# A change to a kernel

A Trainium2 kernel in Tile. Each change is traced through the code before it is run; then its result is given, and at the end why.

## The inputs

The reference program's inputs, by name, type and shape:

~~~text
x: float32 [64, 128, 256]
ctx_1024: float32 [64, 128, 256]
mask_BxSxS2_ik1: int32 [64, 128, 128]
L0_attn_W_attn: float32 [256, 768]
L0_attn_b_attn: float32 [768]
L0_attn_W_proj: float32 [256, 256]
L0_attn_b_proj: float32 [256]
L0_attn_bias_table: float32 [32, 16]
L0_xattn_Wq: float32 [256, 256]
L0_xattn_Wk: float32 [256, 256]
L0_xattn_Wv: float32 [256, 256]
L0_xattn_Wo: float32 [256, 256]
L0_ffn_w_gate: float32 [704, 256]
L0_ffn_w_up: float32 [704, 256]
L0_ffn_w_down: float32 [256, 704]
~~~

## The kernel

This version passes the check below. Lines that stand in the diff are not repeated here, as marked.

~~~python
import math
from contextlib import ExitStack
import concourse.bass as bass
import concourse.tile as tile
from concourse import mybir
# ... lines 6 to 12 stand in the diff
AX = mybir.AxisListType
# ... lines 14 to 160 stand in the diff
        for b in range(GB):
# ... lines 162 to 358 stand in the diff
                    kn = min(P, FF - kt * P)
# ... lines 360 to 409 stand in the diff
    hot = np.zeros((NBUCKET + 1, 255), np.float32)
    for j in range(255):
        d = j - 127
        if d < 0:
            hot[NBUCKET, j] = 1.0
            continue
        b = d
        if d >= max_exact:
            b = max_exact + int(math.log(d / max_exact) / math.log(128 / max_exact) * (NBUCKET - max_exact))
        hot[min(b, NBUCKET - 1), j] = 1.0
    both = np.zeros((NBUCKET + 1, 2, 256), np.float32)
# ... lines 421 to 462 stand in the diff
        "w_up": i["L0_ffn_w_up"],
        "w_down": i["L0_ffn_w_down"],
    }
def kernel(**inputs):
    import numpy as _np
    import concourse.bacc as _bacc
    from concourse.bass_utils import run_bass_kernel_spmd as _run
    nc = _bacc.Bacc("TRN2", target_bir_lowering=False, num_devices=1)
    arrays, args = {}, []
    for name, a in _layout({k: _np.asarray(v) for k, v in inputs.items()}).items():
        a = _np.ascontiguousarray(a)
        arrays[f"in_{name}_dram"] = a
        args.append(nc.dram_tensor(f"in_{name}_dram", a.shape, mybir.dt.from_np(a.dtype), kind="ExternalInput").ap())
    args.append(nc.dram_tensor("out_0_dram", (NB, T, C), F32, kind="ExternalOutput").ap())
    with tile.TileContext(nc) as tc:
        kernel_body(tc, *args)
    r = _run(nc, [arrays], core_ids=[0])
    return r.results[0]["out_0_dram"]
~~~

## The check

Each version is built for the chip and then run in the instruction-level simulator with its race detector on. The run must end, and the outputs must be finite and agree with the reference within bounds. A version can fail by a data race, a semaphore race, a deadlock, NaN or inf, wrong values, a read of memory that it has not written, or a refusal by the build. The simulator fills memory that was never written with NaN and refuses most reads of bytes that still belong to an earlier tile. Tile gives a tile its slot at its first write; tiles of one tag take their slots in the order in which the code first writes them, while other ready work may be reordered; a deadlock over slots is found when the kernel is built.

## Change 1, to the kernel above

~~~diff
--- before.py
+++ after.py
@@ -6,7 +6,9 @@
 from concourse.masks import make_identity
 from concourse._compat import with_exitstack
 F32 = mybir.dt.float32
+F32R = mybir.dt.float32r
 BF16 = mybir.dt.bfloat16
+F16 = mybir.dt.float16
 I32 = mybir.dt.int32
 AF = mybir.ActivationFunctionType
 ALU = mybir.AluOpType
@@ -14,147 +16,109 @@
 P = 128
 NB, T, C = 64, 128, 256
 H, DK = 16, 16
-NHG, NHR = 4, 4
 NBUCKET = 32
 FF = 704
 QB = 16
 GB = 2
 GT = GB * T
+NG = NB // GB
+HB = 4
 NEG = -(2.0**100)
 EPS = 1e-5
 BELOW_ONE = 1.0 - 2.0**-24
 ROUND_C = 1.5 * 2.0**22
 EXP_BITS = 0x7F800000
+LIFT = 12.0 * math.log(2.0)
 WB = 88
 NKD = 6
+NROW = 6 * DK
+NST = 4
 @with_exitstack
 def kernel_body(
     ctx: ExitStack,
     tc: tile.TileContext,
     x, cx, mask, wq1, wk1, wv1, bq1, bk1, bv1, wp1, bp1, table, onehot, flip,
-    wq2, wk2, kone, wv2, wo2, w_gate, w_up, w_down, out,
+    wq2, wk2, wv2, wo2, w_gate, w_up, w_down, out,
 ):
     nc = tc.nc
     PSUM = bass.MemoryType.PSUM
+    DRAM = bass.MemoryType.DRAM
     const = ctx.enter_context(tc.tile_pool(name="const", bufs=1))
-    ps_mm = ctx.enter_context(tc.tile_pool(name="ps_mm", bufs=4, space=PSUM))
+    ps_mm = ctx.enter_context(tc.tile_pool(name="ps_mm", bufs=3, space=PSUM))
     ps_sc = ctx.enter_context(tc.tile_pool(name="ps_sc", bufs=4, space=PSUM))
+    ps_y = ctx.enter_context(tc.tile_pool(name="ps_y", bufs=1, space=PSUM))
+    io = ctx.enter_context(tc.tile_pool(name="io", bufs=2))
+    act = ctx.enter_context(tc.tile_pool(name="act", bufs=2))
+    att = ctx.enter_context(tc.tile_pool(name="att", bufs=2))
+    ff = ctx.enter_context(tc.tile_pool(name="ff", bufs=1))
+    small = ctx.enter_context(tc.tile_pool(name="small", bufs=4))
+    dram = ctx.enter_context(tc.tile_pool(name="dram", bufs=4, space=DRAM))
     def mm_tile(name):
         return ps_mm.tile([P, 512], F32, tag="mm", name=name)
     ident = const.tile([P, P], F32, name="ident")
     make_identity(nc, ident)
     ident_b = const.tile([P, P], BF16, name="ident_b")
     nc.vector.tensor_copy(ident_b, ident)
-    eps_t = const.tile([P, 1], F32, name="eps_t")
-    nc.vector.memset(eps_t, EPS)
-    def load_w(src, name):
-        t = const.tile([P, src.shape[0] // P, src.shape[1]], F32, name=name)
-        nc.sync.dma_start(t, src.rearrange("(c p) n -> p c n", p=P))
-        return t
-    def load_rows(src, name):
-        t = const.tile([P, src.shape[1]], F32, name=name)
+    ident_r = const.tile([P, P], F32R, name="ident_r")
+    nc.vector.tensor_copy(ident_r, ident)
+    mhalf = const.tile([P, GB], F32, name="mhalf")
+    nc.vector.memset(mhalf, -0.5)
+    def split(dst_h, dst_l, src):
+        nc.scalar.copy(dst_h, src)
+        nc.vector.tensor_tensor(dst_l, src, dst_h.bitcast(F32), ALU.subtract)
+    def load_w(src, name, scale=None):
+        st = ff.tile([P, 2, C], F32, tag="hf", bufs=2, name=f"{name}_st")
+        nc.sync.dma_start(st, src.rearrange("(c p) n -> p c n", p=P))
+        if scale is not None:
+            nc.vector.tensor_scalar(st, st, scale, None, ALU.mult)
+        w = const.tile([P, 2, 2, C], F32R, name=name)
+        split(w[:, 0], w[:, 1], st)
+        return w
+    def load_rows(pool, src, name, **kw):
+        t = pool.tile([P, src.shape[1]], F32, name=name, **kw)
         nc.sync.dma_start(t, src.to_broadcast([P, src.shape[1]]))
         return t
     def load_flat(src, name):
         t = const.tile(list(src.shape), F32, name=name)
         nc.sync.dma_start(t, src)
         return t
-    wk2_sb, wv2_sb = load_w(wk2, "wk2_sb"), load_w(wv2, "wv2_sb")
-    wq1_sb, wk1_sb, wv1_sb = load_w(wq1, "wq1_sb"), load_w(wk1, "wk1_sb"), load_w(wv1, "wv1_sb")
-    wp1_sb = load_w(wp1, "wp1_sb")
-    wq2_sb, wo2_sb = load_w(wq2, "wq2_sb"), load_w(wo2, "wo2_sb")
-    bq1_sb, bk1_sb, kone_sb = load_flat(bq1, "bq1_sb"), load_flat(bk1, "bk1_sb"), load_flat(kone, "kone_sb")
-    bv1_sb, bp1_sb = load_rows(bv1, "bv1_sb"), load_rows(bp1, "bp1_sb")
-    NPAD = 3
-    pads = []
-    for i in range(NPAD):
-        t = const.tile([P, NHG, P], F32, name=f"pad{i}")
-        nc.gpsimd.memset(t, 0.0)
-        pads.append(t)
-    def fp4(pool, dst, src, rows, n, tag, nm):
+    bq1_sb, bk1_sb = load_flat(bq1, "bq1_sb"), load_flat(bk1, "bk1_sb")
+    nc.vector.tensor_scalar(bq1_sb, bq1_sb, 1.0 / math.sqrt(DK), None, ALU.mult)
+    bias_q = const.tile([P, H, T], BF16, name="bias_q")
+    bias_k = const.tile([P, 2, H, T], F32R, name="bias_k")
+    wgu = const.tile([P, 2, 2, 2, FF], F32R, name="wgu")
+    wd = const.tile([P, 2, NKD, C], F32R, name="wd")
+    bvp = const.tile([P, C], F32, name="bvp")
+    qst, kst = [], []
+    for i in range(NST):
+        qst.append(const.tile([P, H, T], BF16, name=f"qst{i}"))
+        kst.append(const.tile([P, H, T], BF16, name=f"kst{i}"))
+        nc.gpsimd.memset(kst[i][NROW : NROW + 2], 1.0)
+    def fp4(dst, src, rows, n, nm, half=False, exact=False):
         nb = n // QB
-        amax = pool.tile([P, nb], F32, tag=f"{tag}_amax", name=f"amax_{nm}")[:rows]
-        rec = pool.tile([P, nb], F32, tag=f"{tag}_rec", name=f"rec_{nm}")[:rows]
-        xn = pool.tile([P, n], F32, tag=f"{tag}_xn", name=f"xn_{nm}")[:rows]
-        st = pool.tile([P, n], F32, tag=f"{tag}_st", name=f"st_{nm}")[:rows]
+        amax = small.tile([P, FF // QB], F32, tag="amax", bufs=2, name=f"amax_{nm}")[:rows, :nb]
+        rec = small.tile([P, FF // QB], F32, tag="rec", bufs=2, name=f"rec_{nm}")[:rows, :nb]
+        xn = ff.tile([P, FF], F32, tag="xn", name=f"xn_{nm}")[:rows, :n]
+        st = ff.tile([P, FF], F32, tag="st", name=f"st_{nm}")[:rows, :n]
+        f = 0.5 if half else 1.0
         def blk(ap):
             return ap.rearrange("p (b k) -> p b k", k=QB)
         def bcast(ap):
             return ap.unsqueeze(2).to_broadcast([rows, nb, QB])
         nc.vector.tensor_reduce(amax, blk(src), AX.X, ALU.max, apply_absolute_value=True)
-        nc.vector.tensor_scalar(amax, amax, 1.0 / 6.0, 1e-12, ALU.mult, ALU.max)
+        nc.vector.tensor_scalar(amax, amax, f / 6.0, 1e-12, ALU.mult, ALU.max)
         nc.vector.reciprocal(rec, amax)
-        nc.vector.tensor_tensor(blk(xn), blk(src), bcast(rec), ALU.mult)
-        nc.vector.tensor_scalar(xn, xn, BELOW_ONE, None, ALU.mult)
-        nc.vector.tensor_scalar(xn.bitcast(I32), xn.bitcast(I32), 1, None, ALU.bitwise_or)
+        if exact:
+            nc.vector.tensor_tensor(blk(xn), blk(src), bcast(rec), ALU.mult)
+            nc.vector.tensor_scalar(xn, xn, BELOW_ONE, None, ALU.mult)
+            nc.vector.tensor_scalar(xn.bitcast(I32), xn.bitcast(I32), 1, None, ALU.bitwise_or)
+        else:
+            nc.vector.scalar_tensor_tensor(blk(xn), blk(src), f * BELOW_ONE, bcast(rec), ALU.mult, ALU.mult)
         nc.vector.tensor_scalar(st.bitcast(I32), xn.bitcast(I32), EXP_BITS, None, ALU.bitwise_and)
         nc.vector.tensor_scalar(st, st, 1.0, ROUND_C, ALU.max, ALU.mult)
         nc.vector.tensor_tensor(xn, xn, st, ALU.add)
         nc.gpsimd.tensor_tensor(xn, xn, st, ALU.subtract)
         nc.gpsimd.tensor_tensor(blk(dst), blk(xn), bcast(amax), ALU.mult)
-    wgu = const.tile([P, 2, 2, FF], F32, name="wgu")
-    wd = const.tile([P, NKD, C], F32, name="wd")
-    bias_q = const.tile([P, NHR, NHG, T], F32, name="bias_q")
-    bias_k = const.tile([P, NHR, NHG, T], F32, name="bias_k")
-    with tc.tile_pool(name="bprep", bufs=1) as bp, tc.tile_pool(
-        name="bdram", bufs=1, space=bass.MemoryType.DRAM
-    ) as bd:
-        tab_sb = bp.tile([NBUCKET + 1, H], F32, name="tab_sb")
-        nc.scalar.dma_start(tab_sb, table)
-        oh_sb = bp.tile([NBUCKET + 1, 2, 256], F32, name="oh_sb")
-        nc.scalar.dma_start(oh_sb, onehot)
-        flip_sb = bp.tile([P, P], F32, name="flip_sb")
-        nc.scalar.dma_start(flip_sb, flip)
-        line = mm_tile("line")
-        nc.tensor.matmul(line[:H, :], tab_sb, oh_sb.rearrange("b o j -> b (o j)"), start=True, stop=True)
-        line_sb = bp.tile([H, 2, 256], F32, name="line_sb")
-        nc.vector.tensor_copy(line_sb.rearrange("h o j -> h (o j)"), line[:H, :])
-        line_d = bd.tile([H, 2, 256], F32, name="line_d")
-        nc.sync.dma_start(line_d, line_sb)
-        for o, dst in ((0, bias_q), (1, bias_k)):
-            rev = bp.tile([P, NHR, NHG, T], F32, name=f"rev{o}")
-            for r in range(NHR):
-                src = bass.AP(
-                    tensor=line_d.tensor,
-                    offset=line_d.offset + r * 512 + o * 256,
-                    ap=[[1, P], [NHR * 512, NHG], [1, T]],
-                )
-                nc.sync.dma_start(rev[:, r], src)
-            for r in range(NHR):
-                fp = mm_tile(f"fl{o}{r}")
-                nc.tensor.matmul(fp, flip_sb, rev[:, r].rearrange("p g t -> p (g t)"), start=True, stop=True)
-                nc.scalar.copy(dst[:, r].rearrange("p g t -> p (g t)"), fp)
-    with tc.tile_pool(name="wprep", bufs=1) as wpool:
-        for m, src in ((0, w_gate), (1, w_up)):
-            wn = wpool.tile([P, 8, C], F32, tag="wn", name=f"wn{m}")
-            wf = wn.rearrange("p a k -> p (a k)")
-            nc.scalar.dma_start(wn[:WB], src.rearrange("(a p) k -> p a k", p=WB))
-            fp4(wpool, wf[:WB], wf[:WB], WB, 8 * C, "w", f"w{m}")
-            for a in range(8):
-                tp = mm_tile(f"wt{m}{a}")
-                for k in range(2):
-                    nc.tensor.transpose(tp[:, k * P : k * P + WB], wn[:WB, a, k * P : (k + 1) * P], ident[:WB, :WB])
-                nc.scalar.copy(
-                    wgu[:, :, m, a * WB : (a + 1) * WB],
-                    tp[:, : 2 * P].rearrange("p (k n) -> p k n", k=2)[:, :, :WB],
-                )
-        wn = wpool.tile([P, 2, FF], F32, tag="wn", name="wnd")
-        wf = wn.rearrange("p a k -> p (a k)")
-        nc.scalar.dma_start(wn, w_down.rearrange("(a p) k -> p a k", p=P))
-        fp4(wpool, wf, wf, P, 2 * FF, "w", "wd")
-        for kt in range(NKD):
-            kn = min(P, FF - kt * P)
-            tp = mm_tile(f"wdt{kt}")
-            for a in range(2):
-                nc.tensor.transpose(tp[:kn, a * P : (a + 1) * P], wn[:, a, kt * P : kt * P + kn], ident)
-            nc.scalar.copy(wd[:kn, kt, :], tp[:kn, :C])
-    io = ctx.enter_context(tc.tile_pool(name="io", bufs=2))
-    act = ctx.enter_context(tc.tile_pool(name="act", bufs=2))
-    qk = ctx.enter_context(tc.tile_pool(name="qk", bufs=3))
-    att = ctx.enter_context(tc.tile_pool(name="att", bufs=2))
-    ff = ctx.enter_context(tc.tile_pool(name="ff", bufs=2))
-    small = ctx.enter_context(tc.tile_pool(name="small", bufs=4))
-    n_pad = [0]
     def layernorm(src, nm):
         st = small.tile([P, GB, 6], F32, tag="bn", name=f"bn_{nm}")
         mv = small.tile([P, GB, 2], F32, tag="mv", name=f"mv_{nm}")
@@ -162,197 +126,288 @@
             nc.vector.bn_stats(st[:, b], src[:, b])
             nc.vector.bn_aggr(mv[:, b], st[:, b])
         rs = small.tile([P, GB], F32, tag="rs", name=f"rs_{nm}")
-        nc.scalar.activation(rs, mv[:, :, 1], AF.Sqrt, bias=eps_t)
-        nc.vector.reciprocal(rs, rs)
-        xn = act.tile([P, GB, C], F32, tag="xn", name=f"ln_{nm}")
-        for b in range(GB):
-            nc.vector.tensor_scalar(
-                xn[:, b], src[:, b], mv[:, b, 0:1], rs[:, b : b + 1], ALU.subtract, ALU.mult
+        nc.vector.tensor_scalar(rs, mv[:, :, 1], EPS, None, ALU.add)
+        nc.gpsimd.tensor_tensor(rs, rs, mhalf, ALU.pow)
+        ln = act.tile([P, GB, C], F32, tag="ln", name=f"ln_{nm}")
+        for b in range(GB):
+            nc.vector.tensor_scalar(ln[:, b], src[:, b], mv[:, b, 0:1], rs[:, b : b + 1], ALU.subtract, ALU.mult)
+        return ln
+    def transposed(src, nm):
+        tp = mm_tile(f"tp_{nm}").rearrange("p (c t) -> p c t", c=2)
+        for b in range(GB):
+            for c in range(2):
+                nc.tensor.transpose(tp[:, c, b * T : (b + 1) * T], src[:, b, c * P : (c + 1) * P], ident)
+        dst = act.tile([P, 2, 2, GT], F32R, tag="xT", name=f"xT_{nm}")
+        split(dst[:, 0], dst[:, 1], tp)
+        return dst
+    def dense(dst, lhs, rhs, nk=2):
+        n = 0
+        for i in range(nk):
+            for a, b in ((0, 0), (0, 1), (1, 0)):
+                nc.tensor.matmul(dst, lhs(a, i), rhs(b, i), start=(n == 0), stop=(n == 3 * nk - 1))
+                n += 1
+    def heads_t(srcT, w, nm, bias=None):
+        pp = mm_tile(f"pp_{nm}").rearrange("p (b t k) -> p b t k", b=GB, t=2)
+        for t in range(2):
+            dense(
+                pp[:, :, t],
+                lambda a, i: w[:, a, i, t * P : (t + 1) * P],
+                lambda a, i: srcT[:, a, i].rearrange("p (b k) -> p b k", b=GB),
             )
-        return xn
-    def transposed(src, tag, nm):
-        dst = act.tile([P, 2, GT], F32, tag=tag, name=f"tr_{nm}")
-        for c in range(2):
-            tp = mm_tile(f"tp_{nm}_{c}")
-            for b in range(GB):
-                nc.tensor.transpose(tp[:, b * T : (b + 1) * T], src[:, b, c * P : (c + 1) * P], ident)
-            nc.scalar.copy(dst[:, c], tp[:, :GT])
+        parts = act.tile([P, GB, 3, 2, T], BF16, tag="parts", name=f"parts_{nm}")
+        rest = act.tile([P, GB, 2, T], F32, tag="rest", bufs=1, name=f"rest_{nm}")
+        hi, mi, lo = (parts[:, :, a].rearrange("p b t k -> p b (t k)") for a in range(3))
+        rest_f = rest.rearrange("p b t k -> p b (t k)")
+        if bias is None:
+            pf = pp.rearrange("p b t k -> p b (t k)")
+            nc.scalar.copy(hi, pf)
+            nc.vector.tensor_tensor(rest_f, pf, hi, ALU.subtract)
+        else:
+            for t in range(2):
+                nc.scalar.activation(parts[:, :, 0, t], pp[:, :, t], AF.Identity, bias=bias[:, t : t + 1])
+                nc.vector.scalar_tensor_tensor(
+                    rest[:, :, t], pp[:, :, t], bias[:, t : t + 1], parts[:, :, 0, t], ALU.add, ALU.subtract
+                )
+        nc.scalar.copy(mi, rest_f)
+        nc.gpsimd.tensor_tensor(lo, rest_f, mi, ALU.subtract)
+        dd = dram.tile([GB, 3, C, T], BF16, tag="dd", name=f"dd_{nm}", bufs=8)
+        for b in range(GB):
+            nc.sync.dma_start(
+                dd[b].rearrange("a (t p) k -> p (a t) k", p=P), parts[:, b].rearrange("p a t k -> p (a t) k")
+            )
+        return dd
+    def values(srcT, w, nm):
+        dst = act.tile([P, GB, H, 3 * DK + 1], BF16, tag="v", bufs=3, name=f"v_{nm}")
+        nc.gpsimd.memset(dst[:, :, :, 3 * DK :], 1.0)
+        for b in range(GB):
+            vp = mm_tile(f"vp_{nm}_{b}")[:, :C]
+            dense(vp, lambda a, i: srcT[:, a, i, b * T : (b + 1) * T], lambda a, i: w[:, a, i])
+            v3 = vp.rearrange("p (h d) -> p h d", d=DK)
+            lo, hi, mi = (dst[:, b, :, i * DK : (i + 1) * DK] for i in range(3))
+            rest = act.tile([P, H, DK], F32, tag="vrest", bufs=1, name=f"vrest_{nm}_{b}")
+            nc.scalar.copy(hi, v3)
+            nc.vector.tensor_tensor(rest, v3, hi, ALU.subtract)
+            nc.scalar.copy(mi, rest)
+            nc.gpsimd.tensor_tensor(lo, rest, mi, ALU.subtract)
         return dst
-    def heads_t(srcT, w, tag, nm, bias=None, scale=None):
-        dst = qk.tile([P, NHG, GT], F32, tag=tag, name=f"{tag}_{nm}")
-        for g in range(NHG):
-            pp = mm_tile(f"pp_{tag}_{nm}_{g}")[:, :GT]
-            for c in range(2):
-                nc.tensor.matmul(pp, w[:, c, g * P : (g + 1) * P], srcT[:, c], start=(c == 0), stop=(c == 1))
-            if bias is None:
-                nc.scalar.mul(dst[:, g], pp, scale)
-            elif scale is None:
-                nc.scalar.activation(dst[:, g], pp, AF.Identity, bias=bias[:, g : g + 1])
-            else:
-                nc.vector.tensor_scalar(dst[:, g], pp, bias[:, g : g + 1], scale, ALU.add, ALU.mult)
-        return dst
-    def values(srcT, w, nm, bias=None):
-        dst = qk.tile([P, GB, H, DK + 1], F32, tag="v", name=f"v_{nm}")
-        nc.gpsimd.memset(dst[:, :, :, DK : DK + 1], 1.0)
-        for b in range(GB):
-            vp = mm_tile(f"vp_{nm}_{b}")
-            for c in range(2):
-                nc.tensor.matmul(vp[:, :C], srcT[:, c, b * T : (b + 1) * T], w[:, c], start=(c == 0), stop=(c == 1))
-            v3 = vp[:, :C].rearrange("p (h d) -> p h d", d=DK)
-            if bias is None:
-                nc.scalar.copy(dst[:, b, :, :DK], v3)
-            else:
-                nc.vector.tensor_tensor(
-                    dst[:, b, :, :DK], v3, bias.rearrange("p (h d) -> p h d", d=DK), ALU.add
+    class Attention:
+        def __init__(self, b, dq, dk, v, w, resid, nm, nmask=None):
+            self.b, self.v, self.nm, self.nmask, self.w, self.resid = b, v, nm, nmask, w, resid
+            self.dq, self.dk = dq[b], dk[b]
+        def load(self, slot):
+            self.q, self.k = qst[slot % NST], kst[slot % NST]
+            qd = self.dq.rearrange("a (d h) k -> (a d) (h k)", h=H)
+            kd = self.dk.rearrange("a (d h) k -> (a d) (h k)", h=H)
+            row = 0
+            for n in (3, 2, 1):
+                nc.sync.dma_start(self.q[row : row + n * DK].rearrange("r h k -> r (h k)"), qd[: n * DK])
+                row += n * DK
+            row = 0
+            for a in (0, 0, 0, 1, 1, 2):
+                nc.sync.dma_start(
+                    self.k[row : row + DK].rearrange("r h k -> r (h k)"), kd[a * DK : (a + 1) * DK]
                 )
-        return dst
-    def scores(lhs, rhs, b, nm, nmask=None, transposed_out=False, rhs_local=False):
-        cols = slice(b * T, (b + 1) * T)
-        banks = [ps_sc.tile([P, NHG, T], F32, tag="sc", name=f"sc_{nm}_{r}") for r in range(NHR)]
-        for g in range(NHG):
-            for r in range(NHR):
-                rows = slice(32 * r, 32 * r + 32)
-                nc.tensor.matmul(
-                    banks[r][:, g],
-                    lhs[rows, g, cols],
-                    rhs[rows, g, :] if rhs_local else rhs[rows, g, cols],
-                    start=(nmask is None or g == 0),
-                    stop=(nmask is None),
-                    skip_group_check=nmask is not None,
-                )
-        if nmask is not None:
-            for r in range(NHR):
-                m, i4 = nmask[:, b], ident_b
-                l, rr = (m, i4) if transposed_out else (i4, m)
-                nc.tensor.matmul(
-                    banks[r],
-                    l,
-                    rr.unsqueeze(1).to_broadcast([P, NHG, T]),
-                    start=False,
-                    stop=True,
-                    skip_group_check=True,
-                )
-        return banks
-    class Attention:
-        def __init__(self, b, qT, kT, v, w, resid, dst, nm, nmask=None):
-            self.b, self.qT, self.kT, self.v, self.nm, self.nmask = b, qT, kT, v, nm, nmask
-            self.w, self.resid, self.dst = w, resid, dst
+                row += DK
         def maxima(self):
-            self.pad = pads[n_pad[0] % NPAD]
-            n_pad[0] += 1
-            banks = scores(self.qT, self.kT, self.b, f"{self.nm}a", self.nmask)
-            for r in range(NHR):
-                src = banks[r]
+            nm = self.nm
+            neg = small.tile([P, H], F32, tag="neg", bufs=2, name=f"neg_{nm}")
+            for g in range(H // HB):
+                bank = ps_sc.tile([P, HB, T], F32, tag="sc", name=f"sa_{nm}_{g}")
+                if self.nmask is not None:
+                    nc.tensor.matmul(
+                        bank,
+                        ident_b,
+                        self.nmask[:, self.b].unsqueeze(1).to_broadcast([P, HB, T]),
+                        start=True, stop=False, skip_group_check=True,
+                    )
+                for r in range(HB):
+                    h = g * HB + r
+                    nc.tensor.matmul(
+                        bank[:, r],
+                        self.q[:NROW, h],
+                        self.k[:NROW, h],
+                        start=(self.nmask is None),
+                        stop=True, skip_group_check=True,
+                    )
                 if self.nmask is None:
-                    src = att.tile([P, NHG, T], F32, tag="sb", name=f"sb_{self.nm}_{r}")
-                    nc.vector.tensor_tensor(src, banks[r], bias_q[:, r], ALU.add)
-                nc.vector.tensor_reduce(self.pad[:, :, 32 * r : 32 * r + 1], src, AX.X, ALU.max, negate=True)
+                    for r in range(HB):
+                        h = g * HB + r
+                        junk = att.tile([P, T], BF16, tag="junk", name=f"junk_{nm}_{h}")
+                        nc.vector.tensor_tensor_reduce(
+                            junk, bank[:, r], bias_q[:, h], op0=ALU.add, op1=ALU.max,
+                            scale=1.0, scalar=NEG, accum_out=neg[:, h : h + 1],
+                        )
+                else:
+                    nc.vector.tensor_reduce(neg[:, g * HB : (g + 1) * HB], bank, AX.X, ALU.max)
+            two = small.tile([P, 2, H], BF16, tag="two", bufs=2, name=f"two_{nm}")
+            nc.vector.tensor_scalar(neg, neg, -1.0, LIFT, ALU.mult, ALU.add)
+            nc.vector.tensor_copy(two[:, 0], neg)
+            nc.vector.tensor_tensor(two[:, 1], neg, two[:, 0], ALU.subtract)
+            tp = mm_tile(f"tm_{nm}").bitcast(BF16)[: 2 * H, :P]
+            nc.tensor.transpose(tp, two.rearrange("p a h -> p (a h)"), ident_b)
+            twoT = small.tile([2 * H, P], BF16, tag="twoT", bufs=2, name=f"twoT_{nm}")
+            nc.scalar.copy(twoT, tp)
+            dm = dram.tile([2 * H, T], BF16, tag="dm", name=f"dm_{nm}")
+            nc.sync.dma_start(dm, twoT)
+            nc.sync.dma_start(
+                self.q[NROW : NROW + 2].rearrange("r h k -> r (h k)"),
+                dm.rearrange("(a h) k -> a (h k)", a=2),
+            )
         def exps(self):
-            pt = mm_tile(f"pt_{self.nm}")
-            for g in range(NHG):
-                nc.tensor.transpose(pt[:, g * T : (g + 1) * T], self.pad[:, g], ident)
-            qa = att.tile([P, NHG, T], F32, tag="qa", name=f"qa_{self.nm}")
-            nc.vector.tensor_tensor(
-                qa,
-                pt.rearrange("p (g t) -> p g t", g=NHG),
-                self.qT[:, :, self.b * T : (self.b + 1) * T],
-                ALU.add,
-            )
-            banks = scores(self.kT, qa, self.b, f"{self.nm}b", self.nmask, transposed_out=True, rhs_local=True)
-            self.pr = att.tile([P, NHR, NHG, T], F32, tag="pr", name=f"pr_{self.nm}")
-            for r in range(NHR):
-                src = banks[r]
+            nm = self.nm
+            self.y = ps_y.tile([P, H, DK + 1], F32, tag="y", name=f"yp_{nm}")
+            for g in range(H // HB):
+                bank = ps_sc.tile([P, HB, T], F32, tag="sc", name=f"sb_{nm}_{g}")
+                hs = slice(g * HB, (g + 1) * HB)
                 if self.nmask is None:
-                    src = self.pr[:, r]
-                    nc.vector.tensor_tensor(src, banks[r], bias_k[:, r], ALU.add)
-                nc.scalar.activation(self.pr[:, r], src, AF.Exp)
+                    for a in range(2):
+                        nc.tensor.matmul(
+                            bank, ident_r, bias_k[:, a, hs], start=(a == 0), stop=False, skip_group_check=True
+                        )
+                else:
+                    nc.tensor.matmul(
+                        bank,
+                        self.nmask[:, self.b],
+                        ident_b.unsqueeze(1).to_broadcast([P, HB, T]),
+                        start=True, stop=False, skip_group_check=True,
+                    )
+                for r in range(HB):
+                    h = g * HB + r
+                    nc.tensor.matmul(
+                        bank[:, r], self.k[: NROW + 2, h], self.q[: NROW + 2, h],
+                        start=False, stop=True, skip_group_check=True,
+                    )
+                pr = att.tile([P, HB, T], F32, tag="pr", name=f"pr_{nm}_{g}")
+                nc.scalar.activation(pr, bank, AF.Exp)
+                ph = att.tile([P, HB, T], F16, tag="ph", bufs=3, name=f"ph_{nm}_{g}")
+                pl = att.tile([P, HB, T], F16, tag="pl", bufs=3, name=f"pl_{nm}_{g}")
+                nc.scalar.copy(ph, pr)
+                nc.gpsimd.tensor_tensor(pl, pr, ph, ALU.subtract)
+                for r in range(HB):
+                    h = g * HB + r
+                    vv = self.v[:, self.b, h]
+                    lo, hi, mi, mi1 = (vv[:, i * DK : (i + 1) * DK] for i in (0, 1, 2, 2))
+                    y = self.y[:, h]
+                    one = vv[:, 3 * DK :]
+                    seq = [
+                        (y[:, :DK], ph, lo), (y[:, :DK], ph, hi), (y, ph, vv[:, 2 * DK :]),
+                        (y[:, :DK], pl, hi), (y, pl, vv[:, 2 * DK :]),
+                    ]
+                    for n, (o, l, m) in enumerate(seq):
+                        nc.tensor.matmul(
+                            o, l[:, r], m, start=(h == 0 and n == 0), stop=(n == 4), skip_group_check=True
+                        )
         def output(self):
-            yp = mm_tile(f"yp_{self.nm}")
-            y3 = yp[:, : H * (DK + 1)].rearrange("p (h d) -> p h d", d=DK + 1)
-            for g in range(NHG):
-                for r in range(NHR):
-                    h = 4 * g + r
-                    nc.tensor.matmul(y3[:, h], self.pr[:, r, g], self.v[:, self.b, h], start=True, stop=True)
-            rden = small.tile([P, H], F32, tag="rden", name=f"rden_{self.nm}")
-            nc.vector.reciprocal(rden, y3[:, :, DK])
-            y = att.tile([P, C], F32, tag="y", name=f"y_{self.nm}")
+            nm = self.nm
+            rden = small.tile([P, H], F32, tag="rden", bufs=2, name=f"rden_{nm}")
+            nc.vector.reciprocal(rden, self.y[:, :, DK])
+            y = att.tile([P, C], F32, tag="y", bufs=1, name=f"y_{nm}")
             nc.vector.tensor_tensor(
                 y.rearrange("p (h d) -> p h d", d=DK),
-                y3[:, :, :DK],
+                self.y[:, :, :DK],
                 rden.unsqueeze(2).to_broadcast([P, H, DK]),
                 ALU.mult,
             )
-            tp = mm_tile(f"yt_{self.nm}")
+            tp = mm_tile(f"yt_{nm}")[:, :C]
             for c in range(2):
                 nc.tensor.transpose(tp[:, c * P : (c + 1) * P], y[:, c * P : (c + 1) * P], ident)
-            yT = att.tile([P, 2, T], F32, tag="yT", name=f"yT_{self.nm}")
-            nc.scalar.copy(yT.rearrange("p c t -> p (c t)"), tp[:, :C])
-            po = mm_tile(f"po_{self.nm}")
-            for c in range(2):
-                nc.tensor.matmul(po[:, :C], yT[:, c], self.w[:, c], start=(c == 0), stop=(c == 1))
-            nc.vector.tensor_tensor(self.dst, po[:, :C], self.resid, ALU.add)
-    NG = NB // GB
-    x1s, x2s = {}, {}
+            yT = att.tile([P, 2, 2, T], F32R, tag="yT", bufs=1, name=f"yT_{nm}")
+            split(yT[:, 0], yT[:, 1], tp.rearrange("p (c t) -> p c t", c=2))
+            po = mm_tile(f"po_{nm}")[:, :C]
+            dense(po, lambda a, i: yT[:, a, i], lambda a, i: self.w[:, a, i])
+            nc.vector.tensor_tensor(self.resid, po, self.resid, ALU.add)
+    tab_sb = small.tile([NBUCKET + 1, H], F32, name="tab_sb", bufs=1)
+    nc.scalar.dma_start(tab_sb, table)
+    oh_sb = ff.tile([NBUCKET + 1, 2, 256], F32, tag="hf", bufs=2, name="oh_sb")
+    nc.scalar.dma_start(oh_sb, onehot)
+    flip_sb = att.tile([P, P], F32, tag="y", bufs=1, name="flip_sb")
+    nc.scalar.dma_start(flip_sb, flip)
+    line = mm_tile("line")
+    nc.tensor.matmul(line[:H, :], tab_sb, oh_sb.rearrange("b o j -> b (o j)"), start=True, stop=True)
+    line_sb = ff.tile([H, 2, 256], F32, tag="hf", bufs=2, name="line_sb")
+    nc.vector.tensor_copy(line_sb.rearrange("h o j -> h (o j)"), line[:H, :])
+    line_d = dram.tile([H, 2, 256], F32, name="line_d", bufs=1)
+    nc.scalar.dma_start(line_d, line_sb)
+    for o in range(2):
+        for g in range(H // HB):
+            rev = ff.tile([P, HB, T], F32, tag="hf", bufs=2, name=f"rev{o}{g}")
+            src = bass.AP(
+                tensor=line_d.tensor,
+                offset=line_d.offset + g * HB * 512 + o * 256,
+                ap=[[1, P], [512, HB], [1, T]],
+            )
+            nc.scalar.dma_start(rev, src)
+            fp = mm_tile(f"fl{o}{g}")
+            nc.tensor.matmul(fp, flip_sb, rev.rearrange("p g t -> p (g t)"), start=True, stop=True)
+            fp = fp.rearrange("p (g t) -> p g t", g=HB)
+            hs = slice(g * HB, (g + 1) * HB)
+            if o == 0:
+                nc.scalar.copy(bias_q[:, hs], fp)
+            else:
+                split(bias_k[:, 0, hs], bias_k[:, 1, hs], fp)
+    xgs, ctxs = {}, {}
+    def load(gi):
+        bs = slice(gi * GB, (gi + 1) * GB)
+        xg = xgs[gi] = io.tile([P, GB, C], F32, tag="xg", bufs=5, name=f"xg{gi}")
+        nc.sync.dma_start(xg, x[bs].rearrange("b t d -> t b d"))
     def self_units(gi):
+        xg = xgs[gi]
+        lnT = transposed(layernorm(xg, f"a{gi}"), f"a{gi}")
+        dq = heads_t(lnT, wq1_sb, f"aq{gi}", bq1_sb)
+        dk = heads_t(lnT, wk1_sb, f"ak{gi}", bk1_sb)
+        v = values(lnT, wv1_sb, f"a{gi}")
+        nc.gpsimd.tensor_tensor(xg, xg, bvp.unsqueeze(1).to_broadcast([P, GB, C]), ALU.add)
+        return [Attention(b, dq, dk, v, wp1_sb, xg[:, b], f"a{gi}_{b}") for b in range(GB)]
+    def cross_keys(gi):
         bs = slice(gi * GB, (gi + 1) * GB)
-        xg = io.tile([P, GB, C], F32, tag="xg", name=f"xg{gi}")
-        nc.sync.dma_start(xg, x[bs].rearrange("b t d -> t b d"))
-        lnT = transposed(layernorm(xg, f"a{gi}"), "lnT", f"a{gi}")
-        qT = heads_t(lnT, wq1_sb, "qT", f"a{gi}", bq1_sb, 1.0 / math.sqrt(DK))
-        kT = heads_t(lnT, wk1_sb, "kT", f"a{gi}", bk1_sb)
-        v = values(lnT, wv1_sb, f"a{gi}", bv1_sb)
-        xb = act.tile([P, GB, C], F32, tag="xb", bufs=3, name=f"xb{gi}")
-        nc.gpsimd.tensor_tensor(xb, xg, bp1_sb.unsqueeze(1).to_broadcast([P, GB, C]), ALU.add)
-        x1 = x1s[gi] = act.tile([P, GB, C], F32, tag="x1", bufs=3, name=f"x1_{gi}")
-        return [Attention(b, qT, kT, v, wp1_sb, xb[:, b], x1[:, b], f"a{gi}_{b}") for b in range(GB)]
-    def cross_units(gi):
-        bs = slice(gi * GB, (gi + 1) * GB)
-        cg = io.tile([P, GB, C], F32, tag="cg", name=f"cg{gi}")
+        cg = io.tile([P, GB, C], F32, tag="cg", bufs=1, name=f"cg{gi}")
         nc.sync.dma_start(cg, cx[bs].rearrange("b t d -> t b d"))
-        mg = io.tile([P, GB, T], I32, tag="mg", name=f"mg{gi}")
+        mg = io.tile([P, GB, T], I32, tag="mg", bufs=1, name=f"mg{gi}")
         nc.sync.dma_start(mg, mask[bs].rearrange("b t s -> t b s"))
         nm = act.tile([P, GB, T], BF16, tag="nm", name=f"nm{gi}")
         nc.vector.tensor_scalar(nm, mg, 0.0, NEG, ALU.is_equal, ALU.mult)
-        cT = transposed(cg, "cT", f"c{gi}")
-        kT = heads_t(cT, wk2_sb, "kT", f"c{gi}", kone_sb)
+        cT = transposed(cg, f"c{gi}")
+        dk = heads_t(cT, wk2_sb, f"ck{gi}")
         v = values(cT, wv2_sb, f"c{gi}")
-        x1 = x1s.pop(gi)
-        lnT = transposed(layernorm(x1, f"c{gi}"), "lnT", f"d{gi}")
-        qT = heads_t(lnT, wq2_sb, "qT", f"c{gi}", scale=1.0 / math.sqrt(DK))
-        x2 = x2s[gi] = act.tile([P, GB, C], F32, tag="x2", bufs=3, name=f"x2_{gi}")
-        return [Attention(b, qT, kT, v, wo2_sb, x1[:, b], x2[:, b], f"c{gi}_{b}", nm) for b in range(GB)]
+        ctxs[gi] = (nm, dk, v)
+    def cross_units(gi):
+        xg = xgs[gi]
+        nm, dk, v = ctxs.pop(gi)
+        lnT = transposed(layernorm(xg, f"c{gi}"), f"d{gi}")
+        dq = heads_t(lnT, wq2_sb, f"cq{gi}")
+        return [Attention(b, dq, dk, v, wo2_sb, xg[:, b], f"c{gi}_{b}", nm) for b in range(GB)]
     def ffn(gi):
         bs = slice(gi * GB, (gi + 1) * GB)
-        x2 = x2s.pop(gi)
-        ln = layernorm(x2, f"f{gi}")
+        xg = xgs.pop(gi)
+        ln = layernorm(xg, f"f{gi}")
         lnf = ln.rearrange("p b d -> p (b d)")
-        fp4(ff, lnf, lnf, P, GB * C, "q", f"x{gi}")
+        fp4(lnf, lnf, P, GB * C, f"x{gi}")
+        xT = transposed(ln, f"f{gi}")
         yield
-        xT = transposed(ln, "fT", f"f{gi}")
         hfs = []
         for b in range(GB):
-            cols = slice(b * T, (b + 1) * T)
-            hf = ff.tile([P, FF], F32, tag="hf", name=f"hf{gi}_{b}", bufs=3)
+            hf = ff.tile([P, FF], F32, tag="hf", bufs=2, name=f"hf{gi}_{b}")
             for half in range(2):
                 nn = slice(half * (FF // 2), (half + 1) * (FF // 2))
-                gp = mm_tile(f"gp{gi}_{b}_{half}")
-                up = mm_tile(f"up{gi}_{b}_{half}")
+                gp = mm_tile(f"gp{gi}_{b}_{half}")[:, : FF // 2]
+                up = mm_tile(f"up{gi}_{b}_{half}")[:, : FF // 2]
                 for m, dst in ((0, gp), (1, up)):
-                    for c in range(2):
-                        nc.tensor.matmul(
-                            dst[:, : FF // 2], xT[:, c, cols], wgu[:, c, m, nn], start=(c == 0), stop=(c == 1)
-                        )
-                nc.scalar.activation(hf[:, nn], gp[:, : FF // 2], AF.Silu)
-                nc.vector.tensor_tensor(hf[:, nn], up[:, : FF // 2], hf[:, nn], ALU.mult)
+                    dense(
+                        dst,
+                        lambda a, i: xT[:, a, i, b * T : (b + 1) * T],
+                        lambda a, i: wgu[:, a, i, m, nn],
+                    )
+                th = ff.tile([P, FF // 2], F32, tag="th", name=f"th{gi}_{b}_{half}")
+                nc.scalar.activation(th, gp, AF.Tanh, scale=0.5)
+                nc.vector.scalar_tensor_tensor(hf[:, nn], th, 1.0, gp, ALU.add, ALU.mult)
+                nc.vector.tensor_tensor(hf[:, nn], up, hf[:, nn], ALU.mult)
+            fp4(hf, hf, P, FF, f"h{gi}_{b}", half=True)
             hfs.append(hf)
-        yield
-        for b in range(GB):
-            fp4(ff, hfs[b], hfs[b], P, FF, "q", f"h{gi}_{b}")
-        yield
-        og = io.tile([P, GB, C], F32, tag="og", name=f"og{gi}")
+            yield
         for b in range(GB):
             hf = hfs[b]
-            hT = ff.tile([P, NKD, T], F32, tag="hT", name=f"hT{gi}_{b}")
+            hT = ff.tile([P, 2, NKD - 1, T], F32R, tag="hT", name=f"hT{gi}_{b}")
+            hE = ff.tile([P, T], F32R, tag="hE", name=f"hE{gi}_{b}")
             for k0, k1 in ((0, 4), (4, NKD)):
                 tp = mm_tile(f"ht{gi}_{b}_{k0}")
                 for kt in range(k0, k1):
@@ -360,50 +415,123 @@
                     nc.tensor.transpose(
                         tp[:kn, (kt - k0) * T : (kt - k0 + 1) * T], hf[:, kt * P : kt * P + kn], ident
                     )
-                if k0 == 0:
-                    nc.scalar.copy(hT[:, 0:4].rearrange("p k t -> p (k t)"), tp)
-                else:
-                    nc.scalar.copy(hT[:, 4], tp[:, :T])
-                    nc.scalar.copy(hT[:64, 5], tp[:64, T : 2 * T])
-            po = mm_tile(f"dp{gi}_{b}")
+                kf = min(k1, NKD - 1)
+                tf = tp[:, : (kf - k0) * T].rearrange("p (k t) -> p k t", t=T)
+                split(hT[:, 0, k0:kf], hT[:, 1, k0:kf], tf)
+                if k1 == NKD:
+                    te = tp[:64, T : 2 * T]
+                    nc.scalar.copy(hE[:64], te)
+                    nc.vector.tensor_tensor(hE[64:], te, hE[:64].bitcast(F32), ALU.subtract)
+            po = mm_tile(f"dp{gi}_{b}")[:, :C]
+            dense_n = [(hT[:, a, i], wd[:, w, i]) for i in range(NKD - 1) for a, w in ((0, 0), (0, 1), (1, 0))]
+            dense_n += [(hE, wd[:, 0, NKD - 1]), (hE, wd[:, 1, NKD - 1])]
+            for n, (l, r) in enumerate(dense_n):
+                nc.tensor.matmul(po, l, r, start=(n == 0), stop=(n == len(dense_n) - 1))
+            nc.vector.tensor_tensor(xg[:, b], po, xg[:, b], ALU.add)
+            if b == GB - 1:
+                nc.scalar.dma_start(out[bs].rearrange("b t d -> t b d"), xg)
+        yield
+    def prep_ffn():
+        for m, src in ((0, w_gate), (1, w_up)):
+            for a0 in range(0, 8, 2):
+                wn = ff.tile([P, FF], F32, tag="hf", bufs=2, name=f"wn{m}{a0}")[:WB, : 2 * C]
+                w3 = wn.rearrange("p (a k) -> p a k", a=2)
+                nc.scalar.dma_start(
+                    w3, src[a0 * WB : (a0 + 2) * WB].rearrange("(a p) k -> p a k", p=WB)
+                )
+                fp4(wn, wn, WB, 2 * C, f"w{m}{a0}", exact=True)
+                tp = mm_tile(f"wt{m}{a0}").rearrange("p (k a n) -> p k a n", k=2, a=2)
+                for a in range(2):
+                    for k in range(2):
+                        nc.tensor.transpose(tp[:, k, a, :WB], w3[:, a, k * P : (k + 1) * P], ident[:WB, :WB])
+                for a in range(2):
+                    nn = slice((a0 + a) * WB, (a0 + a + 1) * WB)
+                    split(wgu[:, 0, :, m, nn], wgu[:, 1, :, m, nn], tp[:, :, a, :WB])
+        nc.vector.memset(wd[64:, 1, NKD - 1].bitcast(F32), 0.0)
+        for a in range(2):
+            wn = ff.tile([P, FF], F32, tag="hf", bufs=2, name=f"wnd{a}")
+            nc.scalar.dma_start(wn, w_down[a * P : (a + 1) * P])
+            fp4(wn, wn, P, FF, f"wd{a}", exact=True)
+            nn = slice(a * P, (a + 1) * P)
             for kt in range(NKD):
                 kn = min(P, FF - kt * P)
-                nc.tensor.matmul(po[:, :C], hT[:kn, kt], wd[:kn, kt], start=(kt == 0), stop=(kt == NKD - 1))
-            nc.vector.tensor_tensor(og[:, b], po[:, :C], x2[:, b], ALU.add)
-        nc.scalar.dma_start(out[bs].rearrange("b t d -> t b d"), og)
-        yield
-    def turns():
-        for m in range(NG + 1):
-            mine = self_units(m) if m < NG else [None] * GB
-            theirs = [None] * GB
-            for b in range(GB):
-                yield mine[b]
-                if b == 0 and m >= 1:
-                    theirs = cross_units(m - 1)
-                yield theirs[b]
-        for _ in range(3):
-            yield None
-    def steps():
-        for gi in range(NG):
-            for _ in ffn(gi):
-                yield gi
-    FIRST_FFN = 4 * GB + 2
-    assert GB == 2
-    line_up = [None] * 3
-    feed, ffn_steps = turns(), steps()
-    for n in range(2 * GB * (NG + 1) + 3):
-        if line_up[-2]:
-            line_up[-2].exps()
-        if line_up[-3]:
-            line_up[-3].output()
-        if n >= FIRST_FFN:
-            next(ffn_steps)
-        unit = next(feed)
-        if unit:
-            unit.maxima()
-        line_up.append(unit)
-    for _ in ffn_steps:
-        pass
+                tp = mm_tile(f"wdt{a}{kt}")[:kn, :P]
+                nc.tensor.transpose(tp, wn[:, kt * P : kt * P + kn], ident)
+                split(wd[:kn, 0, kt, nn], wd[:kn, 1, kt, nn], tp)
+                if kn < P:
+                    nc.scalar.copy(wd[64:, 0, kt, nn], tp)
+    load(0)
+    wq1_sb = load_w(wq1, "wq1_sb", 1.0 / math.sqrt(DK))
+    wk1_sb, wv1_sb = load_w(wk1, "wk1_sb"), load_w(wv1, "wv1_sb")
+    def bias_out():
+        bv = small.tile([P, 2], F32, bufs=1, name="bv_sb")
+        nc.scalar.dma_start(bv, bv1)
+        wf = ff.tile([P, 2, C], F32, tag="hf", bufs=2, name="wp_f")
+        nc.sync.dma_start(wf, wp1.rearrange("(c p) n -> p c n", p=P))
+        bp = load_rows(att, bp1, "bp_sb", tag="y", bufs=1)
+        tp = mm_tile("bvp_ps")[:, :C]
+        for c in range(2):
+            nc.tensor.matmul(
+                tp, bv[:, c : c + 1].to_broadcast([P, P]), wf[:, c], start=(c == 0), stop=(c == 1)
+            )
+        nc.vector.tensor_tensor(bvp, tp, bp, ALU.add)
+    bias_out()
+    sched = {}
+    def at(n, f):
+        sched.setdefault(n, []).append(f)
+    units = {}
+    LAST = 4 * NG + 16
+    for gi in range(NG):
+        n0 = 4 * gi
+        for b in range(GB):
+            units[n0 + b] = ("a", gi, b)
+            units[n0 + 6 + b] = ("c", gi, b)
+    made = {}
+    def make(kind, gi):
+        made[kind, gi] = self_units(gi) if kind == "a" else cross_units(gi)
+    wp1_sb = load_w(wp1, "wp1_sb")
+    make("a", 0)
+    wk2_sb, wv2_sb = load_w(wk2, "wk2_sb"), load_w(wv2, "wv2_sb")
+    wq2_sb, wo2_sb = load_w(wq2, "wq2_sb", 1.0 / math.sqrt(DK)), load_w(wo2, "wo2_sb")
+    live = {}
+    ffns = {}
+    AHEAD = NST - 1
+    def load_unit(n):
+        if n in units:
+            kind, gi, b = units[n]
+            made[kind, gi][b].load(n)
+    for n in range(AHEAD):
+        load_unit(n)
+    for n in range(LAST):
+        for k in (2,):
+            if n - k in live:
+                live.pop(n - k).output()
+        if n - 1 in live:
+            live[n - 1].exps()
+        fg = (n - 10) // 4
+        if n >= 10 and 0 <= fg < NG:
+            if fg not in ffns:
+                ffns[fg] = ffn(fg)
+            next(ffns[fg], None)
+        if n in units:
+            kind, gi, b = units[n]
+            live[n] = made[kind, gi][b]
+            live[n].maxima()
+        gi, r = n // 4, n % 4
+        if r == 0 and gi + 1 < NG:
+            load(gi + 1)
+        if r == 1 and gi + 1 < NG:
+            make("a", gi + 1)
+        if r == 2 and gi < NG:
+            cross_keys(gi)
+        if r == 3 and gi < NG:
+            make("c", gi)
+        if n == 2:
+            prep_ffn()
+        load_unit(n + AHEAD)
+    for f in ffns.values():
+        for _ in f:
+            pass
 def _buckets():
     import numpy as np
     max_exact = NBUCKET // 2
@@ -421,42 +549,30 @@
     both[:, 0, :255] = hot[:, ::-1]
     both[:, 1, :255] = hot
     return both
-def _padded_heads(w):
-    import numpy as np
-    o = np.zeros(w.shape[:-1] + (NHG, NHR, 32), w.dtype)
-    o[..., 1 : 1 + DK] = w.reshape(w.shape[:-1] + (NHG, NHR, DK))
-    return o
+def _by_dim(w):
+    return w.reshape(w.shape[:-1] + (H, DK)).swapaxes(-1, -2).reshape(w.shape)
 def _layout(i):
     import numpy as np
     wa, ba = i["L0_attn_W_attn"], i["L0_attn_b_attn"]
-    def cols(w):
-        return _padded_heads(w).reshape(w.shape[0], NHG * P)
-    def rows(b, one=False):
-        o = _padded_heads(b)
-        if one:
-            o[..., 0] = 1.0
-        return np.ascontiguousarray(o.reshape(NHG, P).T)
     table = np.full((NBUCKET + 1, H), NEG, np.float32)
     table[:NBUCKET] = i["L0_attn_bias_table"]
-    zero = np.zeros((C,), np.float32)
     return {
         "x": i["x"],
         "cx": i["ctx_1024"],
         "mask": i["mask_BxSxS2_ik1"],
-        "wq1": cols(wa[:, :C]),
-        "wk1": cols(wa[:, C : 2 * C]),
+        "wq1": _by_dim(wa[:, :C]),
+        "wk1": _by_dim(wa[:, C : 2 * C]),
         "wv1": wa[:, 2 * C :],
-        "bq1": rows(ba[:C]),
-        "bk1": rows(ba[C : 2 * C], one=True),
-        "bv1": ba[2 * C :].reshape(1, C),
+        "bq1": _by_dim(ba[:C]).reshape(2, P).T,
+        "bk1": _by_dim(ba[C : 2 * C]).reshape(2, P).T,
+        "bv1": ba[2 * C :].reshape(2, P).T,
         "wp1": i["L0_attn_W_proj"],
         "bp1": i["L0_attn_b_proj"].reshape(1, C),
         "table": table,
         "onehot": _buckets(),
         "flip": np.eye(P, dtype=np.float32)[::-1],
-        "wq2": cols(i["L0_xattn_Wq"].T),
-        "wk2": cols(i["L0_xattn_Wk"].T),
-        "kone": rows(zero, one=True),
+        "wq2": _by_dim(i["L0_xattn_Wq"].T),
+        "wk2": _by_dim(i["L0_xattn_Wk"].T),
         "wv2": i["L0_xattn_Wv"].T,
         "wo2": i["L0_xattn_Wo"].T,
         "w_gate": i["L0_ffn_w_gate"],
~~~

### Trace

1. Hunks in order.
   - Constants: F32R, F16, LIFT, NROW=96, NST=4 are added; NHG, NHR and `kone` go.
   - Pools: PSUM becomes `ps_mm` 3, `ps_sc` 4, `ps_y` 1. A DRAM pool `dram` is added.
   - `split` and `load_w` make high/low F32R pairs. `qst`/`kst` are four fixed slots each. `fp4` gains `half` and `exact`.
   - `layernorm` uses `pow`. `transposed`, `dense`, `heads_t` (through DRAM `dd`) and `values` (49 columns per head) are rewritten.
   - `Attention` gains `load`; `maxima` and `exps` use 98 rows; `output` adds in place into `xg`.
   - Bias setup, `ffn` (Tanh, `hE`), `prep_ffn`, `bias_out` and the schedule are new; `_by_dim` replaces head padding.

2. Space, in bytes per partition.
   - const: identities and `mhalf` 1312, eight weights 32768, two biases 64, `bias_q` 4096, `bias_k` 16384, `wgu` 22528, `wd` 12288, `bvp` 1024, `qst`+`kst` 32768; sum 123232.
   - io: 10240+2048+1024 = 13312. act: 4096+8192+6144+2048+9408+1024+1024 = 31936.
   - att: 512+4096+3072+3072+1024+2048 = 13824. ff: 5632+2816+2816+1408+5120+512 = 18304. small: about 2300.
   - Total about 202900. The Trainium skill puts usable SBUF near 208 KiB, 212992, so about 10 KB remains. PSUM is 3+4+1 = 8 banks, exactly full.

3. Does the schedule read anything before it is made? Group gi has a-units 4gi, 4gi+1 and c-units 4gi+6, 4gi+7, so no two units share an n.
   - `make("a", gi+1)` runs at n=4gi+1, and `load_unit(n + AHEAD)` for unit 4gi+4 follows in that iteration.
   - `make("c", gi)` at 4gi+3 comes after `output` of 4gi+1 in the same iteration, and before the load of unit 4gi+6.
   - `ffn(gi)` starts at 4gi+10; the output of 4gi+7 was at 4gi+9. The last c-unit is 131, and ffn 31 runs 134 to 137, below LAST=144.
   - At the start, units 0 and 1 are loaded and 2 is absent from `units`. `bvp` is written by `bias_out()` before `make("a", 0)`. `wgu`/`wd` are made at n=2, first read at n=11.

4. `qst` slots: unit n+3 loads at the end of n into the slot of unit n-1, whose `exps()` ran earlier in that iteration. Rows 0–95 come from `load`, q rows 96–97 from the `dm` DMA, and k rows 96–97 from the memset to 1.0, which `load` never overwrites. All 98 rows are written before `exps`.

5. Slot lifetimes.
   - `xg`: loading gi+1 at n=4gi finds gi-3..gi live, four plus one new = 5.
   - `v`: v_c(gi) at 4gi+2 coexists with v_a(gi+1) and v_c(gi-1); v_a(gi) had its last `exps` at the head of that iteration. Three suffice.
   - `nm`: made 4gi+2, last read 4gi+8, next two at 4gi+6 and 4gi+10; two suffice.
   - `hf`: two per ffn, both done in the fourth step, before the next ffn. `y` in PSUM: `output(n-2)` precedes `exps(n-1)`.

6. `xT` has two slots. At n=10 ffn 0 takes one and holds it into n=12; `cross_keys(2)` takes the other; at n=11 `transposed(..., "d2")` wants a third. Does it deadlock? c2's readers (`heads_t`, `values`) all precede d2 and need nothing from it, so its slot returns to the tag's free slots, and slots are taken from that free pool. It would close into a cycle only under strict rotation. At n=13 ffn 0's copy is free.

7. PSUM tags: `mm` needs at most `gp`+`up`, or `tp` then `po`; three hold. In `sc` each bank is consumed before the fifth is written.

8. Written-bits. The y bank: `start=(h == 0 and n == 0)` clears the whole bank once. The Trainium skill says a matmul without that flag overwrites where the bit is clear. For each head the lo product overwrites 16 columns, hi adds, then `vv[:, 2 * DK :]` adds 16 and overwrites column 16. Heads use disjoint columns. In `heads_t` the t=1 start clears only bits; t=0 data is complete. The masked `maxima` starts over the full 512 columns and then accumulates.

9. Values of attention. q rows are hi,mi,lo,hi,mi,hi against k hi,hi,hi,mi,mi,lo: six right products. `_by_dim` puts channel d*16+h, matching `"a (d h) k -> (a d) (h k)"`. The shift is per query and so cancels; LIFT raises the peak to 4096, inside F16 for `ph`. A BF16 `bias_q` only affects the shift. A masked entry at -2^100 gives exp 0. The denominator column sums `ph` and `pl`, as the numerator does. `bvp` = bv·wp+bp is right because weights sum to one.

10. Values of the FFN. `(th + 1) * gp` is twice SiLU; `half=True` halves it in both `amax` and `xn`. Dropping the bitwise_or leaves a factor BELOW_ONE that still lowers each source by one ulp, so only rare near-ties could move.
   - `hE`: rows 0–63 high, 64–127 low. `wd[64:, 0, 5]` repeats the high weight, `wd[64:, 1, 5]` is zero. Two matmuls give hi·hi + lo·hi + hi·lo, and all 128 rows are written.

11. Operand legality. `te` is PSUM and `hE[:64]` is the sole SBUF tensor input, so no two SBUF inputs start in different quadrants; the output starts at 64. GpSimd operations (`pow`, `pl`, `lo`) touch SBUF only. The BF16 transpose writes aligned even runs. F32R pairs meet F32R. Open points: `wd[64:, 1, NKD - 1].bitcast(F32)` feeds an F32R matmul from a plain memset, F16 meets BF16 in the y matmuls, and `ALU.pow` runs on GpSimd. The Trainium skill does not say any is refused.

12. DMA order: `dd` and `dm` are pool tiles, so write-then-read is tracked. `line_d` is read through a raw AP on its tensor as before, now from the scalar queue for both sides, and Tile supplies the wait.

13. Weighing: no certain fault was found. The riskiest new access is the third `xT` tile at n=11, closed by the release of c2's slot after `v = values(cT, wv2_sb, f"c{gi}")`. Residual risk lies in a builder refusal of step 11's operands. The forecast is a pass.

Verdict before the run: it passes the check (chance of passing: 75 in 100).

### Result

The version passed the check.

## Why change 1 passed

A near version deadlocked:

~~~text
DeadlockException: Deadlock detected!
Tile xg5_4727 (needed by I-4728, InstDMACopy from kernel.py::350) is waiting for a slot of tag 'xg' of pool 'io' (bufs=5); all of that tag's slots are held by xg0_173, xg1_406, xg2_1309, xg3_2336, xg4_3514.
Tile cg5_6592 (needed by I-6593, InstDMACopy from kernel.py::362) is waiting for a slot of tag 'cg' of pool 'io' (bufs=1); all of that tag's slots are held by cg4_5379.
Tile mg6_7807 (needed by I-7808, InstDMACopy from kernel.py::364) is waiting for a slot of tag 'mg' of pool 'io' (bufs=1); all of that tag's slots are held by mg5_6594.
[cut]
~~~

From that version to this one (the hunks that bear on the fault; 4 others are left out):

~~~diff
--- before.py
+++ after.py
@@ -429,5 +431,5 @@
             if b == GB - 1:
                 nc.scalar.dma_start(out[bs].rearrange("b t d -> t b d"), xg)
-            yield
+        yield
     def prep_ffn():
         for m, src in ((0, w_gate), (1, w_up)):
~~~

The easiest break is the `xg` tag with `bufs=5`. An `xg` tile stays live from `load(gi)` until the out DMA at `b == GB - 1` in `ffn`. The loop calls `next(ffns[fg], None)` once for each n with `fg = (n - 10) // 4`, so each `ffn` gets exactly four steps. The passing `ffn` yields four times: after `transposed`, once per `b` in the gate loop, and once after the down loop. Its fourth step, at n=4gi+13, therefore issues the out DMA. `load(5)` is written at n=16; xg0 finished at n=13, so xg1 to xg4 plus xg5 fit.

The near version yielded inside the down loop: five yields against four steps. The second down half and the out DMA moved to the drain `for f in ffns.values():`, after every load. The message shows this: xg5 waits while xg0 to xg4 hold all slots. The dedented `yield` prevents it. The `cg` and `mg` waits are likely consequences.

The deciding rule, that a slot returns only after the tile's last accessor, is not stated by the message, but its holder list fits it: the step count puts the last use of each of xg0 to xg4 in the drain.

The trace in hindsight. Step 5 decided it: "four plus one new = 5" recounts correctly, but it uses the end of `ffn` at n=4gi+13 without setting the yields against the four `next` calls. One detail of step 1 is false: `maxima` does not use 98 rows in its scores, since it multiplies `self.q[:NROW, h]` by `self.k[:NROW, h]`, 96 rows; only `exps` reads `NROW + 2`. `maxima` only writes q rows 96 and 97, so the verdict does not rest on it. Step 6's free-slot pool and step 12's "Tile supplies the wait" were assumptions about Tile. The pass settles that no slot cycle arose in `xT` and that the build took step 11's open operands: the bitcast memset, F16 with BF16, and `ALU.pow` on GpSimd. It says nothing of the chip.

To carry over. When a generator is stepped a fixed number of times per group and its last segment holds the final use of a pooled tile, count its yields against those steps; a segment left to a drain after the loop keeps its tile's slot held, until the tag has none left.
